# A change to a kernel

A Trainium2 kernel in raw Bass. Each change is traced through the code before it is run; then its result is given, and at the end why.

## The inputs

From the reference program:

~~~python
kernel_name = 'mk_cond_seq_d1_seqx_r4_e9ce3f'
~~~

The reference program's inputs, by name, type and shape:

~~~text
x: float32 [2, 1024, 288]
cond_1152: float32 [2, 288]
L0_cond_w_adaln: float32 [288, 1728]
L0_cond_b_adaln: float32 [1728]
L0_cond_w_qkv: float32 [288, 864]
L0_cond_b_qkv: float32 [864]
L0_cond_w_proj: float32 [288, 288]
L0_cond_b_proj: float32 [288]
L0_cond_w_gate: float32 [288, 4]
L0_cond_w1: float32 [4, 288, 1152]
L0_cond_b1: float32 [4, 1152]
L0_cond_w2: float32 [4, 1152, 288]
L0_cond_b2: float32 [4, 288]
~~~

## The kernel

This version passes the check below. Parts that the changes do not touch are left out, as marked.

~~~python
import math
from contextlib import ExitStack
import concourse.bass as bass
from concourse import mybir
ALU = mybir.AluOpType
ACT = mybir.ActivationFunctionType
AX = mybir.AxisListType
F32 = mybir.dt.float32
F32R = mybir.dt.float32r
F16 = mybir.dt.float16
I32 = mybir.dt.int32
U32 = mybir.dt.uint32
P = 128
B, N, C = 2, 1024, 288
T = B * N
NT = T // P
NH, HD = 16, 18
# ... lines 18 to 20 left out
NG = NH // GH
GG = B * NG
GC = GH * HD
HALF = N // 2
KT = N // P
QT = HALF // P
# ... lines 27 to 46 left out
def split_weights(eng, hi, lo, raw, done):
# ... lines 48 to 51 left out
    for i, q in enumerate((1, 3)):
        s = slice(q * HP, q * HP + REM)
# ... lines 54 to 61 left out
def rounds(*stages, extra=None):
    for r in range(min(0, *(d for d, _ in stages)), NT + max(d for d, _ in stages)):
# ... lines 64 to 68 left out
def build_kernel(nc, x, cond, w_adaln, b_adaln, w_qkv, b_qkv, w_proj, b_proj, w_gate, w1, b1, w2, b2, out):
    outer = ExitStack()
    def sb(stack, name, shape, dt=F32):
        return stack.enter_context(nc.sbuf_tensor(name, shape, dt))
    def far(stack, name, shape, dt=F32):
        return stack.enter_context(nc.sbuf_tensor(name, shape, dt, side="right"))
    def pb(stack, name, shape, dt=F32):
# ... lines 76 to 82 left out
    with outer:
# ... lines 84 to 99 left out
        with before_experts:
# ... lines 101 to 103 left out
            with setup_and_attention:
                v_aug = sb(setup_and_attention, "v_aug", [P, NT, NH, HA])
                wqk = (sb(setup_and_attention, "wqk_raw", [P, 3, 2, GC]),
                       sb(setup_and_attention, "wqk_hi", [P, 3, 2, GH, HP], F32R),
                       sb(setup_and_attention, "wqk_lo", [P, 2, 2, GH, HP], F32R),
                       sb(setup_and_attention, "bqk", [P, GG, 2]),
                       sem(setup_and_attention, "w_ld"), sem(setup_and_attention, "w_split"),
                       sem(setup_and_attention, "bias_ld"))
                heads = HeadParts(nc, sb, sem, setup_and_attention, x_hi, x_lo, wqk)
                late.stage_in(heads.parts)
                setup(nc, sb, pb, sem, xt, cond, w_adaln, b_adaln, w_qkv, b_qkv, x_hi, x_lo, mod_late, g_mlp, ident,
                      half_neg, v_aug, wqk, heads, outputs_in.tiles)
                late.projection_weights(far, before_experts)
                attention(nc, sb, pb, sem, w_qkv, ident, v_aug, wqk, heads, o_dram, late, outputs_in, mod_late)
# ... lines 118 to 137 left out
class LateWeights:
# ... lines 139 to 197 left out
    def store_expert_biases(self, eng):
        eng.wait_ge(self.tail_ld, 48)
        eng.wait_ge(self.eb_ok, 2)
        for e in range(NE):
            s = slice(e * HT, (e + 1) * HT)
# ... lines 203 to 207 left out
    def load_tail_chunk(self, eng, i):
        c = slice(i * C, (i + 1) * C)
# ... lines 210 to 220 left out
    def store_tail_chunk(self, eng, i):
        c = slice(i * C, (i + 1) * C)
# ... lines 223 to 256 left out
    def load_piece(self, eng, e, i):
# ... lines 258 to 261 left out
        if i < 3:
            c = slice(i * self.PIECE, (i + 1) * self.PIECE)
# ... lines 264 to 268 left out
        else:
            r = slice((i - 3) * self.PIECE, (i - 2) * self.PIECE)
            eng.dma_start(buf[:, :, 0:C], self.w2[e, r].rearrange("(k p) n -> p k n", p=P))\
               .then_inc(self.piece_ld[i % 2], 16)
    def piece(self, e, i):
        (w1s, w2s), raw = self.places[e], self.raw(e, i)
        if i < 3:
            c = slice(i * self.PIECE, (i + 1) * self.PIECE)
            hi, lo = (w[:, :, c] for w in w1s)
        else:
            r = slice(3 * (i - 3), 3 * (i - 2))
# ... lines 280 to 284 left out
    def piece_high(self, act, e, i):
        raw, hi, _ = self.piece(e, i)
# ... lines 287 to 293 left out
    def split_piece(self, pool, e, i):
        raw, hi, _ = self.piece(e, i)
# ... lines 296 to 306 left out
def split_group_weights(eng, wqk, g):
    wqk_raw, wqk_hi, wqk_lo, _, w_ld, w_split, _ = wqk
# ... lines 309 to 315 left out
    for i, q in enumerate((1, 3)):
        r = slice(q * HP, q * HP + REM)
# ... lines 318 to 320 left out
class HeadParts:
    Q_LO, Q_HI, K_HI, K_LO = range(4)
    BLOCK = 64
    MAX_ROW = 3 * HD
# ... lines 325 to 337 left out
    def ones_rows(self, pool, i):
        for hh in range(2):
            s = slice(hh * self.BLOCK + HP, (hh + 1) * self.BLOCK)
            pool.memset(f32(self.stacks[i][s, :, 1]), 1.0).then_inc(self.ones_ok, 1)
            pool.wait_ge(self.ones_ok, 2 * i + hh + 1)
    def products(self, g, a, half, bank, some=slice(0, len(PRODUCTS))):
# ... lines 344 to 366 left out
    def load_stack(self, eng, g, some=range(GH)):
        eng.wait_ge(self.parts_ok, self.parts_count(g, 3))
        eng.wait_ge(self.ones_ok, 2 * min(g + 1, self.STACKS))
        kinds = (slice(self.Q_HI, self.K_HI + 1), slice(self.Q_HI, self.K_LO + 1, 2), slice(self.Q_LO, self.K_HI + 1, 2))
        for h in some:
            for q, kind in enumerate(kinds):
                row = (h % 2) * self.BLOCK + q * HD
# ... lines 374 to 376 left out
def setup(nc, sb, pb, sem, xt, cond, w_adaln, b_adaln, w_qkv, b_qkv, x_hi, x_lo, mod_late, g_mlp, ident, half_neg, v_aug,
          wqk, heads, h):
# ... lines 379 to 381 left out
    with ctx:
# ... lines 383 to 436 left out
        def _(sp):
            for b in range(B):
                sp.dma_start(cond_t[:, :, b], cond[b].rearrange("(k p) -> p k", p=KC)).then_inc(cond_ld, 16)
            for part, cols in enumerate((slice(0, EARLY), slice(EARLY, MOD))):
# ... lines 441 to 457 left out
            heads.load_stack(sp, 0, (0, 1))
        @block.gpsimd
        def _(pool):
# ... lines 461 to 472 left out
            for i in range(2):
                heads.ones_rows(pool, i)
            def roots(b):
                s = slice(b * KT, (b + 1) * KT)
# ... lines 477 to 485 left out
            def first_group(r):
# ... lines 487 to 491 left out
                if r - 2 in UNITS_AT:
                    heads.low(pool, 0, UNITS_AT.index(r - 2))
            rounds((2, add_shift), extra=first_group)
        @block.scalar
        def _(act):
# ... lines 497 to 514 left out
            def first_group(r):
                if r - 1 in UNITS_AT:
# ... lines 517 to 519 left out
                    heads.high(act, 0, u, mod_ps[u % 2])
                    heads.whole(act, 0, u, mod_ps[u % 2])
            rounds((5, high_part), (3, remainder), (0, normalise), extra=first_group)
            heads.load_stack(act, 0, (2, 3))
        @block.vector
        def _(dve):
# ... lines 526 to 543 left out
            def variances(b):
                s = slice(b * KT, (b + 1) * KT)
                dve.wait_ge(mv_ok, (b + 1) * KT)
                nc.vector.tensor_scalar(veps[:, s], mv[:, s, 1], LN_EPS, None, ALU.add).then_inc(veps_ok, 1)
            def shifts(b):
                s = slice(b * KT, (b + 1) * KT)
# ... lines 550 to 570 left out
            def scale(t):
                dve.wait_ge(xn_ok, t + 1)
                if t >= 2:
                    dve.wait_ge(h_ok, t - 1)
                nc.vector.tensor_tensor(xm[:, t % 2], xn[:, t % 2], mod_early[:, t // KT, SC_MSA:SC_MSA + C],
                                        ALU.mult).then_inc(xm_ok, 1)
            def low_parts(t):
                s = slice(t * P, (t + 1) * P)
                dve.wait_ge(hi_ok, t + 1)
                nc.vector.tensor_tensor(x_lo[:, :, s], t_ps[t % 3][:, 0:2], f32(x_hi[:, 0:2, s]), ALU.subtract)
                nc.vector.tensor_tensor(x_hi[2 * HP:P, 2, s], t_ps[t % 3][2 * HP:P, 2], f32(x_hi[2 * HP:P, 2, s]),
                                        ALU.subtract).then_inc(lo_ok, 1)
            def values(t):
                dve.wait_ge(v_mm, t + 1)
                nc.vector.tensor_tensor(v_aug[:, t, :, 0:HD], v_ps[t % 2][:, 0:C].rearrange("p (h d) -> p h d", d=HD),
                                        bv[:].rearrange("p (h d) -> p h d", d=HD), ALU.add).then_inc(v_ok, 1)
            def beside(r):
                if 2 * B + r < len(MOD_BLOCKS):
                    modulation(2 * B + r)
                for i in (2 * r, 2 * r + 1):
                    if i < KT:
                        tile_stats(KT + i)
                    if 0 <= i - 2 < KT:
                        tile_moments(KT + i - 2)
                if r == 5:
                    variances(1)
                if r == 6:
                    shifts(1)
            rounds((12, values), (6, low_parts), (1, scale), extra=beside)
        @block.tensor
        def _(pe):
            def modulation(i):
                b, j = MOD_BLOCKS[i]
                if i in (0, 2 * B):
                    pe.wait_ge(wa_ld[i // (2 * B)], 32)
                if i >= 3:
                    pe.wait_ge(mod_ok, i - 2)
                for k in range(KN):
                    rows = slice(0, KC + (k == KN - 1))
                    mm = nc.tensor.matmul(mod_ps[i % 3][:, 0:C], silu_b[rows, k, b], wa[rows, k, j * C:(j + 1) * C],
                                          start=(k == 0), stop=(k == KN - 1))
                mm.then_inc(mod_mm, 1)
            pe.wait_ge(silu_ok, KN + 1)
            for i in range(2 * B):
                modulation(i)
            pe.wait_ge(const_ok, 3)
            pe.wait_ge(wv_ok, 4)
            def transposes(t):
                pe.wait_ge(rem_ok, t + 1)
                if t >= 3:
                    pe.wait_ge(lo_ok, t - 2)
                for k in range(3):
                    mm = nc.tensor.transpose(t_ps[t % 3][:, k], h[:, t % 4, k * P:(k + 1) * P], ident[:])
                mm.then_inc(t_ok, 1)
            def values(t):
                pe.wait_ge(lo_ok, t + 1)
                if t >= 2:
                    pe.wait_ge(v_ok, t - 1)
                for i, (xs, xk, ws, wk) in enumerate(PRODUCTS):
                    mm = nc.tensor.matmul(v_ps[t % 2][:, 0:C], (x_hi, x_lo)[xs][:, xk, t * P:(t + 1) * P],
                                          (wv_hi, wv_lo)[ws][:, wk], start=(i == 0), stop=(i == 6))
                mm.then_inc(v_mm, 1)
            def beside(r):
                if 2 * B + r < len(MOD_BLOCKS):
                    modulation(2 * B + r)
                if r in UNITS_AT:
                    u = UNITS_AT.index(r)
                    if u == 0:
                        pe.wait_ge(w_split, 4)
                        pe.wait_ge(mod_ok, len(MOD_BLOCKS))
                    if u >= 2:
                        pe.wait_ge(heads.proj_ok, u - 1)
                    pe.wait_ge(lo_ok, QT * (u // 2 + 1))
                    heads.multiply(0, u, mod_ps[u % 2])
            rounds((11, values), (4, transposes), extra=beside)
STEPS = 2 * KT
PAIRS = GH // 2
BLOCKS = 2 * GH * QT
PAIR_BLOCKS = 2
S_BANKS = 3
# ... lines 651 to 656 stand in the diff
    return UNITS + before + GH * st + h + sum(st > at for at in PROJ_AT if g + 2 < GG)
def proj_item(g, u):
    return u if g == 1 else score_item(g - 2, PROJ_AT[u], GH - 1) + 1
class MaxPlan:
    def __init__(self):
        self.lead, self.steps, self.last = [], [[] for _ in range(STEPS * GG)], []
        self.rows_at, self.out_at, self.count, self.block = {}, {}, 0, 0
        self.maxima(self.lead, BLOCKS)
        self.turn(self.lead, "rows", 0)
        self.maxima(self.lead, AHEAD)
        due = []
        for t, items in enumerate(self.steps):
            g, st = t // STEPS, t % STEPS
            begun = self.block // BLOCKS
            self.maxima(items, AHEAD + RATE * t + 2)
            for turn in due:
                self.turn(items, "rows", turn)
            if st == KT + 2:
                self.turn(items, "out", 2 * g)
            if st == 2 and g >= 1:
                self.turn(items, "out", 2 * g - 1)
# ... lines 678 to 683 stand in the diff
            if self.block + n > upto:
                break
            items.append((self.count, "max", self.block // BLOCKS, self.block % BLOCKS, n))
            self.block, self.count = self.block + n, self.count + 1
    def turn(self, items, kind, turn):
        (self.rows_at if kind == "rows" else self.out_at)[turn] = self.count
        items.append((self.count, kind, turn, 0, 0))
        self.count += 1
def attention(nc, sb, pb, sem, w_qkv, ident, v_aug, wqk, heads, o_dram, late, outputs_in, mod_late):
    ctx = ExitStack()
    with ctx:
        wqk_raw, _, _, _, w_ld, w_split, _ = wqk
        proj_mm, parts_ok, stack_ld = heads.proj_mm, heads.parts_ok, heads.stack_ld
        heads.stacks.append(sb(ctx, "stack2", [P, 2, 2, 2, HALF], F32R))
        stack = heads.stacks
        negmax = sb(ctx, "negmax", [P, 2, BLOCKS])
        rowmax = sb(ctx, "rowmax", [P, 2, GH * QT])
        rows_hi = sb(ctx, "rows_hi", [GH * QT, 2, P], F32R)
        rows_lo = sb(ctx, "rows_lo", [GH * QT, 2, P], F32R)
        probs = sb(ctx, "probs", [P, 2, GH, HALF])
        o_sb = sb(ctx, "o_sb", [P, 2, HALF])
        rsum = sb(ctx, "rsum", [P, 2, QT * GH])
        o_norm = sb(ctx, "o_norm", [P, 2, QT * GH, HD])
        late.tail_buffers(sb, ctx)
        s_ps = [pb(ctx, f"s_ps{i}", [P, HALF]) for i in range(S_BANKS)]
        m_ps = [pb(ctx, f"m_ps{i}", [P, 2, HALF]) for i in range(2)]
        o_ps = pb(ctx, "o_ps", [P, HALF])
        zero_ok = sem(ctx, "zero_ok")
        max_mm = sem(ctx, "max_mm")
        max_free = sem(ctx, "max_free")
        rowmax_ok = sem(ctx, "rowmax_ok")
        rows_step = sem(ctx, "rows_step")
        rows_ld = [[sem(ctx, f"rows_ld{i}_{j}") for j in range(PAIRS)] for i in range(2)]
        slot_mm = sem(ctx, "slot_mm")
        slot_free = sem(ctx, "slot_free")
        pv_free = sem(ctx, "pv_free")
        o_evac = sem(ctx, "o_evac")
        rsum_ok = sem(ctx, "rsum_ok")
        out_st = outputs_in.stored
        plan = MaxPlan()
        def max_bank(n):
            return m_ps[n % 2][:, 0]
        block = ctx.enter_context(nc.Block())
        @block.sync
        def _(sp):
            def load_w(g):
                if g < GG:
                    sp.wait_ge(w_split, 4 * g)
                    load_group_weights(sp, w_qkv, wqk_raw, w_ld, g)
            def load_stack(g):
                if g >= heads.STACKS:
                    sp.wait_ge(slot_mm, score_item(g - heads.STACKS, STEPS - 1, GH - 1) + 1)
                heads.load_stack(sp, g)
            def load_rows_of_max(g, half):
                sp.wait_ge(max_free, 2 + plan.rows_at[2 * g + half] + 1)
                for j in range(PAIRS):
                    for part, rows in enumerate((rows_hi, rows_lo)):
                        for hh in range(2):
                            row = hh * heads.BLOCK + heads.MAX_ROW + part
                            r = slice((hh * PAIRS + j) * QT, (hh * PAIRS + j + 1) * QT)
                            sp.dma_start(f32(stack[g % heads.STACKS][row:row + 1, j, 0, half])
                                         .rearrange("a (t n) -> a t n", t=QT),
                                         f32(rows[r, half]))\
                              .then_inc(rows_ld[half][j], 16)
            def store(g, half):
                sp.wait_ge(max_free, 2 + plan.out_at[2 * g + half] + 1)
                c = (g % NG) * GC
                sp.dma_start(o_dram[g // NG, half, :, :, c:c + GC],
                             o_norm[:, half].rearrange("p (t h) d -> p t (h d)", h=GH)).then_inc(out_st[half], 16)
            load_w(2)
            load_rows_of_max(0, 0)
            heads.load_stack(sp, 1, (2, 3))
            for g in range(GG):
                load_w(g + 3)
                if g >= 1:
                    store(g - 1, 1)
                load_rows_of_max(g, 1)
                if g == 1:
                    late.load_tails(sp)
                if g == 2:
# ... lines 764 to 768 left out
                if g == GG - 2:
                    for h in range(GH):
                        sp.wait_ge(stack_ld[h], 48 * GG)
# ... lines 772 to 774 left out
                if g == GG - 1:
# ... lines 776 to 778 left out
                if g + 1 < GG:
                    load_rows_of_max(g + 1, 0)
                if g + 2 < GG:
                    load_stack(g + 2)
                if g == GG - 2:
                    for i in (2, 3):
                        late.load_piece(sp, 0, i)
            for half in range(2):
                sp.wait_ge(out_st[half], 16 * (GG - 1))
            for t in range(outputs_in.BUFS):
                outputs_in.load(sp, t)
            store(GG - 1, 1)
        @block.gpsimd
        def _(pool):
            def split_w(g):
                if g < GG:
# ... lines 795 to 799 left out
            def parts(g, u):
                half, a = u // 2, u % 2
                hi, lo = ((heads.Q_HI, heads.Q_LO), (heads.K_HI, heads.K_LO))[a]
# ... lines 803 to 806 left out
                nc.gpsimd.tensor_copy(heads.parts[:, hi, half], heads.proj_f[:, u % 2]).then_inc(parts_ok, 1)
                pool.wait_ge(parts_ok, heads.parts_count(g, u) - 1)
                nc.gpsimd.tensor_tensor(heads.parts[:, lo, half], heads.proj_f[:, u % 2],
                                        f32(heads.parts[:, hi, half]), ALU.subtract).then_inc(parts_ok, 1)
            split_w(1)
            late.clear_bias_rows(nc.gpsimd)
            for g in range(1, GG):
# ... lines 814 to 816 left out
                if g == 1:
                    heads.ones_rows(pool, 2)
# ... lines 819 to 822 left out
            pool.wait_ge(slot_mm, proj_item(GG - 1, UNITS - 1) + 1)
# ... lines 824 to 827 left out
        def _(act):
            act.sem_inc(slot_free, S_BANKS)
            def project(g, u):
                k = proj_item(g, u)
                act.wait_ge(slot_mm, k + 1)
                act.wait_ge(parts_ok, heads.parts_count(g, u) - 4)
                nc.scalar.activation(heads.proj_f[:, u % 2], s_ps[k % S_BANKS][:], ACT.Identity,
                                     bias=wqk[3][:, g, u % 2:u % 2 + 1]).then_inc(slot_free, 1)
            def exponential(g, st, h):
                k = score_item(g, st, h)
                act.wait_ge(slot_mm, k + 1)
                if h == 0:
                    act.wait_ge(pv_free, 16 * g + st + 1)
                nc.scalar.activation(probs[:, st % 2, h], s_ps[k % S_BANKS][:], ACT.Exp, scale=SCALE)\
                  .then_inc(slot_free, 1)
            def out_of_bank(turn):
                act.wait_ge(pv_free, 2 + KT * (turn + 1))
                if turn >= 2:
                    act.wait_ge(max_mm, plan.out_at[turn - 2] + 1)
# ... lines 847 to 849 left out
            heads.load_stack(act, 1, (0, 1))
            for g in range(GG):
                for st in range(STEPS):
                    for h in range(GH):
                        exponential(g, st, h)
                    if st == 0 and g >= 1:
                        out_of_bank(2 * g - 1)
                    if st == KT:
                        out_of_bank(2 * g)
                    if st in PROJ_AT and g + 2 < GG:
                        project(g + 2, PROJ_AT.index(st))
            out_of_bank(2 * GG - 1)
        @block.vector
        def _(dve):
            nc.vector.memset(o_ps[:], 0.0).then_inc(zero_ok, 1)
            dve.sem_inc(max_free, 2)
            def maxima(n, turn, first, count):
                half = turn % 2
                dve.wait_ge(max_mm, n + 1)
                nc.vector.tensor_reduce(negmax[:, half, first:first + count], m_ps[n % 2][:], AX.X, ALU.max, negate=True)\
                  .then_inc(max_free, 1)
                if first + count == BLOCKS:
                    dve.wait_ge(max_free, 2 + n + 1)
# ... lines 873 to 875 left out
            def rows(n, turn):
# ... lines 877 to 884 left out
                nc.vector.tensor_tensor(rows_lo[:, half], bank[0:GH * QT, 0:P], f32(rows_hi[:, half]),
                                        ALU.subtract).then_inc(max_free, 1)
            def normalise(n, turn):
# ... lines 888 to 892 left out
                if g >= 1:
                    dve.wait_ge(out_st[half], 16 * g)
                nc.vector.tensor_tensor(o_norm[:, half], o[:, :, 0:HD],
                                        rsum[:, half].unsqueeze(2).broadcast_to([P, QT * GH, HD]),
                                        ALU.mult).then_inc(max_free, 1)
            def item(n, kind, turn, first, count):
                if kind == "max":
                    maxima(n, turn, first, count)
                elif kind == "rows":
                    rows(n, turn)
                else:
                    normalise(n, turn)
            for items in (plan.lead, *plan.steps, plan.last):
                for it in items:
                    item(*it)
        @block.tensor
        def _(pe):
            pe.sem_inc(pv_free, 2)
            def project(g, u, some):
                k = proj_item(g, u)
                if some.start == 0:
                    if u == 0:
                        pe.wait_ge(w_split, 4 * (g + 1))
                    pe.wait_ge(slot_free, k + 1)
                mm = heads.products(g, u % 2, u // 2, s_ps[k % S_BANKS][:], some)
                if some.stop == len(PRODUCTS):
                    mm.then_inc(slot_mm, 1)
            def maxima(n, turn, first, count):
                g, half = turn // 2, turn % 2
                s = g % heads.STACKS
                pe.wait_ge(max_free, n + 1)
                for i in range(count):
                    if half == 0 and (first + i) % (BLOCKS // PAIRS) == 0:
                        for hh in range(2):
                            pe.wait_ge(stack_ld[2 * ((first + i) // (BLOCKS // PAIRS)) + hh], 48 * (g + 1))
                    hh, kh, qt, j = ((first + i) % 2, (first + i) // 2 % 2, (first + i) // 4 % QT,
                                     (first + i) // (4 * QT))
                    r = slice(hh * heads.BLOCK, hh * heads.BLOCK + heads.MAX_ROW)
                    mm = nc.tensor.matmul(m_ps[n % 2][:, i], stack[s][r, j, 0, half, qt * P:(qt + 1) * P], stack[s][r, j, 1, kh],
                                          start=True, stop=True)
                mm.then_inc(max_mm, 1)
            def rows(n, turn):
                pe.wait_ge(max_free, n + 1)
                pe.wait_ge(rowmax_ok, turn + 1)
                nc.tensor.transpose(max_bank(n)[0:GH * QT, 0:P], rowmax[:, turn % 2], ident[:]).then_inc(max_mm, 1)
            def outputs(n, turn):
                pe.wait_ge(max_free, n + 1)
                pe.wait_ge(o_evac, turn + 1)
                for t in range(QT):
                    mm = nc.tensor.transpose(max_bank(n)[:, t * P:(t + 1) * P], o_sb[:, turn % 2, t * P:(t + 1) * P],
                                             ident[:])
                mm.then_inc(max_mm, 1)
            def item(n, kind, turn, first, count):
                if kind == "max":
                    maxima(n, turn, first, count)
                elif kind == "rows":
                    rows(n, turn)
                else:
                    outputs(n, turn)
            def scores(g, st, j):
                half, kt, s = st // KT, st % KT, g % heads.STACKS
                if kt == 0:
                    pe.wait_ge(rows_ld[half][j], 64 * (g + 1))
                for hh in range(2):
                    k = score_item(g, st, 2 * j + hh)
                    pe.wait_ge(slot_free, k + 1)
                    r = slice(hh * heads.BLOCK, hh * heads.BLOCK + heads.MAX_ROW + 2)
                    nc.tensor.matmul(s_ps[k % S_BANKS][:], stack[s][r, j, 1, kt // QT, (kt % QT) * P:(kt % QT + 1) * P],
                                     stack[s][r, j, 0, half], start=True, stop=True).then_inc(slot_mm, 1)
            def values(g, st):
                half, kt = st // KT, st % KT
                pe.wait_ge(slot_free, S_BANKS + score_item(g, st, GH - 1) + 1)
                if kt == 0:
                    n = 2 * g + half
                    if n == 0:
                        pe.wait_ge(zero_ok, 1)
                    else:
                        pe.wait_ge(o_evac, n)
                tile = (g // NG) * KT + kt
                for h in range(GH):
# ... lines 973 to 978 stand in the diff
                    unit, second = divmod(i - 3, 2)
                    project(1, unit, slice(4, len(PRODUCTS)) if second else slice(0, 4))
            for g in range(GG):
                for st in range(STEPS):
                    items = plan.steps[STEPS * g + st]
                    scores(g, st, 0)
                    for it in items[:1]:
                        item(*it)
                    if st >= 1:
                        values(g, st - 1)
                    elif g >= 1:
                        values(g - 1, STEPS - 1)
# ... lines 991 to 996 stand in the diff
                    for it in items[2:]:
# ... lines 998 to 1006 stand in the diff
    QUAD = P // HP
    PIECES_FROM = 11
    with ctx:
        o_in = outputs_in.tiles
        sb(ctx, "place1", [P, EXPERT_WORDS], F32R)
        late.w_raw = sb(ctx, "w_raw1", [P, 2, 3, late.PIECE])
        x_t = sb(ctx, "x2_t", [P, 2, QUAD, 3, P])
        gate_t = sb(ctx, "gate_t", [P, 2, P])
        x_in = sb(ctx, "xr", [P, DEEP, C])
        ot_hi = sb(ctx, "ot_hi", [P, 3, 3, P], F32R)
        ot_lo = sb(ctx, "ot_lo", [P, 3, 2, P], F32R)
        x1 = sb(ctx, "x1", [P, DEEP, C])
        stats = sb(ctx, "stats2", [P, 2, 6])
        mv = sb(ctx, "mv2", [P, 4, 2])
        veps = sb(ctx, "veps2", [P, NT])
        rstd = sb(ctx, "rstd2", [P, NT])
        xc = sb(ctx, "xc", [P, 3, C])
        xs = sb(ctx, "xs", [P, 3, C])
        h = sb(ctx, "h2", [P, 4, 3 * P])
        to_ps = [pb(ctx, f"to_ps{i}", [P, 3, P]) for i in range(3)]
        y_ps = [pb(ctx, f"y_ps{i}", [P, 512]) for i in range(2)]
        tx_ps = [pb(ctx, f"tx_ps{i}", [P, 3, P]) for i in range(2)]
        quad_ps, back_ps = gate_bank[:, 0:P], gate_bank[:, P:2 * P]
        xr_ld = [sem(ctx, f"xr_ld{i}") for i in range(DEEP)]
        xn_st = [sem(ctx, f"xn_st{i}") for i in range(4)]
        h_one = sem(ctx, "h_one")
        orem_ok = sem(ctx, "orem_ok")
        to_mm = sem(ctx, "to_mm")
        ohi_ok = sem(ctx, "ohi_ok")
        olo_ok = sem(ctx, "olo_ok")
        y_mm = sem(ctx, "y_mm")
        x1_ok = sem(ctx, "x1_ok")
        stat_ok = sem(ctx, "stat_ok2")
        mv_ok = sem(ctx, "mv_ok2")
        veps_ok = sem(ctx, "veps_ok2")
        rstd_ok = sem(ctx, "rstd_ok2")
        xc_ok = sem(ctx, "xc_ok")
        xs_ok = sem(ctx, "xs_ok")
        h_ok = sem(ctx, "h_ok2")
        rem_ok = sem(ctx, "rem_ok2")
        tx_mm = sem(ctx, "tx_mm")
        xt_ok = sem(ctx, "xt_ok2")
        quad_mm = sem(ctx, "quad_mm")
        quad_ok = sem(ctx, "quad_ok")
        block = ctx.enter_context(nc.Block())
        @block.sync
        def _(sp):
            def load(t):
                if t >= 4:
                    sp.wait_ge(to_mm, t - 3)
                    if t == KT:
                        for half in range(2):
                            sp.wait_ge(outputs_in.stored[half], 16 * GG)
                    outputs_in.load(sp, t)
            def load_x(t):
                if t >= DEEP:
                    sp.wait_ge(x1_ok, t - DEEP + 1)
                sp.dma_start(x_in[:, t % DEEP], xt[:, t]).then_inc(xr_ld[t % DEEP], 16)
            def store(t):
                sp.wait_ge(x1_ok, t + 1)
                sp.dma_start(ot[:, t], x1[:, t % DEEP]).then_inc(x1_st[t % DEEP], 16)
            def store_row(t):
                sp.wait_ge(rem_ok, t + 1)
                sp.dma_start(xn_dram[:, t], h[:, t % 4]).then_inc(xn_st[t % 4], 16)
            def piece(r):
                i, odd = divmod(r - PIECES_FROM, 2)
                if odd == 0 and 0 <= i < late.PIECES:
                    late.load_piece(sp, 1, i)
            rounds((13, store_row), (8, store), (2, load_x), (-2, load), extra=piece)
            for i in range(DEEP):
                sp.wait_ge(x1_st[i], 16 * len(range(i, NT, DEEP)))
            for i in range(4):
                sp.wait_ge(xn_st[i], 16 * NT // 4)
        @block.gpsimd
        def _(pool):
            nc.gpsimd.memset(h[:, :, C + 2 * REM:C + 2 * REM + 2], 1.0).then_inc(h_one, 1)
            nc.gpsimd.memset(h[:, :, C + 2 * REM + 2:3 * P], 0.0).then_inc(h_one, 1)
            def root(t):
                pool.wait_ge(veps_ok, t + 1)
                nc.gpsimd.tensor_tensor(rstd[:, t:t + 1], veps[:, t:t + 1], half_neg[:, t:t + 1], ALU.pow)\
# ... lines 1087 to 1100 left out
        def _(act):
# ... lines 1102 to 1135 left out
        def _(dve):
# ... lines 1137 to 1177 left out
        def _(pe):
# ... lines 1179 to 1227 left out
def mixture(nc, sb, pb, sem, out, xn_dram, g_mlp, ident, gate_bank, logits, late, weights, add_st):
# ... lines 1229 to 1236 left out
    with ctx:
# ... lines 1238 to 1251 left out
        with routing:
# ... lines 1253 to 1272 left out
            count = routing_buffer("r_count", [NE])
# ... lines 1274 to 1358 left out
        def _(sp):
# ... lines 1360 to 1366 left out
        def _(pool):
# ... lines 1368 to 1432 left out
        def _(act):
# ... lines 1434 to 1471 left out
        def _(dve):
# ... lines 1473 to 1476 left out
            for i in range(NE):
                for js, beat in ((slice(0, i), ALU.is_gt), (slice(i + 1, NE), ALU.is_ge)):
# ... lines 1479 to 1493 left out
            nc.vector.tensor_reduce(count[:], chosen[:], AX.X, ALU.add).then_inc(count_ok, 1)
# ... lines 1495 to 1604 left out
            def x_low(j):
                rem = slice(2 * HP, BIAS_AT)
# ... lines 1607 to 1610 left out
            def hidden_low(j):
                for c in range(UP):
                    s = slice(3 * c, 3 * (c + 1))
# ... lines 1614 to 1644 left out
        def _(pe):
# ... lines 1646 to 1648 left out
            nc.tensor.matmul(counts[:, 0:NE], before[:], count[:], start=True, stop=True)
            nc.tensor.matmul(counts[:, NE:2 * NE], ones[:], count[:], start=True, stop=True).then_inc(count_mm, 1)
# ... lines 1651 to 1734 left out
~~~

## The check

Each version is built for the chip and then run in the instruction-level simulator with its race detector on. The run must end, and the outputs must be finite and agree with the reference within bounds. A version can fail by a data race, a semaphore race, a deadlock, NaN or inf, wrong values, a read of memory that it has not written, or a refusal by the build. The simulator fills memory that was never written with NaN and refuses most reads of bytes that still belong to an earlier tile.

## Change 1, to the kernel above

~~~diff
--- before.py
+++ after.py
@@ -651,6 +651,7 @@
 AHEAD = 44
 RATE = 4
 PROJ_AT = (1, 4, 7, 10)
+WARM_FROM = 6
 UNITS = len(PROJ_AT)
 def score_item(g, st, h):
     before = sum(GH * STEPS + UNITS * (i + 2 < GG) for i in range(g))
@@ -678,6 +679,7 @@
             self.maxima(items, AHEAD + RATE * (t + 1))
             due = range(begun, self.block // BLOCKS)
         self.turn(self.last, "out", 2 * GG - 1)
+        self.last_max = max(it[0] for items in self.steps for it in items if it[1] == "max")
     def maxima(self, items, upto):
         while self.block < min(upto, 2 * GG * BLOCKS):
             n = PAIR_BLOCKS
@@ -973,6 +975,12 @@
                     mm = nc.tensor.matmul(o_ps[h * HP:h * HP + HA], v_aug[:, tile, (g % NG) * GH + h],
                                           probs[:, st % 2, h], start=(kt == 0), stop=(kt == KT - 1))
                 mm.then_inc(pv_free, 1)
+            def warm(count):
+                for _ in range(count):
+                    for hh in range(2):
+                        r = slice(hh * heads.BLOCK, hh * heads.BLOCK + heads.MAX_ROW)
+                        nc.tensor.matmul(m_ps[hh][:, 1], stack[0][r, 0, 0, 0, 0:P], stack[0][r, 0, 1, 0], start=True,
+                                         stop=True)
             for i, it in enumerate(plan.lead):
                 item(*it)
                 if 3 <= i < 3 + 2 * UNITS:
@@ -991,6 +999,9 @@
                     scores(g, st, 1)
                     for it in items[1:2]:
                         item(*it)
+                    if g == GG - 1 and st >= WARM_FROM:
+                        pe.wait_ge(max_free, 2 + plan.last_max + 1)
+                        warm(1)
                     unit = PROJ_AT.index(st) if st in PROJ_AT and g + 2 < GG else None
                     if unit is not None:
                         project(g + 2, unit, slice(0, 4))
@@ -998,9 +1009,12 @@
                         item(*it)
                     if unit is not None:
                         project(g + 2, unit, slice(4, len(PRODUCTS)))
+            warm(4)
             values(GG - 1, STEPS - 1)
+            warm(6)
             for it in plan.last:
                 item(*it)
+            warm(8)
 def between(nc, sb, pb, sem, xt, ot, outputs_in, mod_late, ident, half_neg, xn_dram, gate_bank, logits, late, x1_st):
     ctx = ExitStack()
     DEEP = X1_BUFS
~~~

### Trace

1. The hunks, in order.
 - Hunk 1: constant `WARM_FROM = 6`.
 - Hunk 2: `self.last_max`, the largest item number of kind "max" in `plan.steps`.
 - Hunk 3: `warm(count)`, which per trip issues two matmuls into `m_ps[0][:, 1]` and `m_ps[1][:, 1]`. They read `stack[0]`, partitions 0:54 and 64:118, and carry no increment.
 - Hunk 4: in group `GG - 1` from step 6 on, a wait on `max_free` and `warm(1)`.
 - Hunk 5: `warm(4)`, `warm(6)` and `warm(8)` around the last values and last item.

2. Sizes. KT = 8, QT = 4 and STEPS = 16. The layout of `heads.BLOCK = 64`, `h % 2` and `h * HP` on 128 partitions gives HP = 32 and GH = 4, so GG = 8, PAIRS = 2, BLOCKS = 32. `MAX_ROW` = 54. `m_ps[i]` is [128, 2, 512] fp32, 4 KiB, two banks each. With three `s_ps` and one `o_ps` that makes 8 banks. Index `[:, 1]` is exactly one bank.

3. The plan by hand. Lead: 16 max items (0 to 15), rows 0 as item 16, then 6 more max items up to block 44. Each step adds 4 blocks, two max items. Step t ends at block 48 + 4t, so t = 0 ends at 48, a middle one, t = 60, at 288, and 512 is reached at t = 116, which is g = 7, st = 4. Before the last max item stand 255 max items, rows 0 to 14 (15 items) and outs 0 to 13 (14 items), so `last_max` = 284. At t = 116 `due` is [15], so rows 15 is item 285 at st = 5. Out 14 is item 286 at st = 10. Out 15 is item 287 in `plan.last`. The tuples hold the count at index 0 and the kind at index 1, as the generator expects.

4. Can a warm matmul overwrite a maximum still being read? DVE reads both banks with `m_ps[n % 2][:]` and then increments `max_free`. The new wait is for 2 + 284 + 1 = 287. The start value is 2 and each item adds one from DVE, so 287 means items 0 to 284 are done. The last max reads of `m_ps[0]` (item 284) and of `m_ps[1]` (an earlier max item) are both finished. That wait orders the first warm write, and the later calls follow it in the same PE stream.

5. Could warm collide with rows 15 or outs 14 and 15, which are read after that wait? PE writes them through `max_bank(n)`, which is `m_ps[n % 2][:, 0]`. In `rows` DVE reads `bank[0:GH * QT, 0:P]`; the definition of `bank` and of `o` in `normalise` are left out, but PE puts that data in bank 0 only, at most 512 columns. Warm writes index 1. The Trainium skill's PSUM page places collisions and the zero region per bank and quadrant, so a `start=True` in bank 1 neither collides with a read of bank 0 nor clears its bits. `o_ps`, whose accumulation is open across most of the warm calls, is another bank again.

6. Row tiles. The same page warns of two TensorE writes from different row tiles into one bank. Warm with hh = 0 (partitions 0:54) always goes to `m_ps[0][:, 1]`, and hh = 1 (64:118) always to `m_ps[1][:, 1]`. Each bank sees a single row tile among the warm writes. The older maxima put hh = i into index i, so bank `m_ps[0][:, 1]` was last written from tile 64. Its DVE read, and so that write, has completed by the wait of step 4. No pair overlaps.

7. Does the new wait deadlock? PE issued item 284 at st = 4, and at st = 5 item 285 makes PE wait `rowmax_ok` ≥ 16. DVE waits `max_free` ≥ 2 + n + 1 for its last block before the row maximum, whose lines are left out apart from that wait. So 287 is reached before PE gets past st = 5, and at st = 6 the wait is already met. DVE reaches item 284 without anything PE would issue from st = 6 on. It closes without a cycle. The only printed incrementer after the initial 2 is DVE in item order, so the count has one source.

8. Operands. `stack[0][r, 0, 0, 0, 0:P]` and `stack[0][r, 0, 1, 0]` are the shapes of `maxima` with j = 0, half = 0, qt = 0 and kh = 0: 54 partitions, 128 stationary columns, 512 moving, F32R, start partitions 0 and 64. Output is [128, 512] fp32, one bank. This is legal for TensorE by the one-bank rule.

9. Who wrote those bytes? Three stacks rotate (`ones_rows` for 0, 1 and then 2, with one appended), so `stack[0]` serves groups 0, 3 and 6, and group 7 uses `stack[1]`. `load_stack` fills rows q * 18 for q = 0 to 2, all 54. PE's `maxima` for group 6 waited for 336 on each `stack_ld`, and group 7 waited for 384. So the group 6 data has landed.

10. Is anything still writing `stack[0]` during group 7? `load_rows_of_max(6, half)` writes rows 54, 55, 118 and 119, outside 0:54 and 64:118. The last `load_stack` on `sp` is for group 7, at g = 5. `outputs_in.load` writes tiles allocated outside the stacks. The late pieces are staged in `heads.parts` by `late.stage_in(heads.parts)`. Lines 772 to 774 and 776 to 778 are left out; no printed line sends them to a stack.

11. The unsignalled tail. `warm(8)` ends PE's stream with no increment. Could a buffer of `between` reuse the bytes of `stack[0]` while these matmuls still read? That depends on the end of `nc.Block()`. The printed code shows what this end must supply: `setup` finishes with DVE `values(15)` writing `v_aug[:, 15]`, for which its PE waits only up to `v_ok` ≥ 14, and attention's PE reads `v_aug` with no wait on `v_ok`. Compute completion is therefore ordered by the block boundary. The code adds explicit end waits for DMAs, as with `x1_st` and `xn_st`. Under that boundary `warm(8)` is done before a new tensor takes its bytes. PSUM banks taken over by `to_ps` are likewise behind it.

12. Position among neighbours. `warm(4)` precedes `values(7, 15)`, which still waits for `slot_free`. `warm(6)` precedes item 287, which waits for `max_free` ≥ 288 and `o_evac` ≥ 16. Warm consumes no slot and increments neither `max_mm` nor `pv_free`, so all later counts stand. No projection is in progress in group 7, since `g + 2 < GG` is false. The warm results are never read.

13. Weighing. No fault was found. The riskiest access is the first write to `m_ps[0][:, 1]` at g = 7, st = 6, against DVE's last two-bank reduction, closed by `pe.wait_ge(max_free, 2 + plan.last_max + 1)`. What remains open is small: the left-out late loads and the block boundary behind `warm(8)`. The version is expected to pass.

Verdict before the run: it passes the check (chance of passing: 93 in 100).

### Result

The version passed the check. It also gave the right result on a Trainium2 chip.

## Why change 1 passed

A near version read memory that it had not written, or went out of bounds:

~~~text
RuntimeError: Attempt to read data for sbuf tensor stack0 (id: 21) accessed memory that's partially uninitialized
~~~

From that version to this one:

~~~diff
--- before.py
+++ after.py
@@ -976,7 +976,10 @@
                                           probs[:, st % 2, h], start=(kt == 0), stop=(kt == KT - 1))
                 mm.then_inc(pv_free, 1)
-            def warm(i, count):
+            def warm(count):
                 for _ in range(count):
-                    nc.tensor.matmul(m_ps[i][:, 1], stack[0][:, 0, 0, 0, 0:P], stack[0][:, 0, 1, 0], start=True, stop=True)
+                    for hh in range(2):
+                        r = slice(hh * heads.BLOCK, hh * heads.BLOCK + heads.MAX_ROW)
+                        nc.tensor.matmul(m_ps[hh][:, 1], stack[0][r, 0, 0, 0, 0:P], stack[0][r, 0, 1, 0], start=True,
+                                         stop=True)
             for i, it in enumerate(plan.lead):
                 item(*it)
@@ -999,5 +1002,5 @@
                     if g == GG - 1 and st >= WARM_FROM:
                         pe.wait_ge(max_free, 2 + plan.last_max + 1)
-                        warm(st % 2, 1)
+                        warm(1)
                     unit = PROJ_AT.index(st) if st in PROJ_AT and g + 2 < GG else None
                     if unit is not None:
@@ -1007,10 +1010,10 @@
                     if unit is not None:
                         project(g + 2, unit, slice(4, len(PRODUCTS)))
-            warm(0, 4)
+            warm(4)
             values(GG - 1, STEPS - 1)
-            warm(1, 6)
+            warm(6)
             for it in plan.last:
                 item(*it)
-            warm(0, 8)
+            warm(8)
 def between(nc, sb, pb, sem, xt, ot, outputs_in, mod_late, ident, half_neg, xn_dram, gate_bank, logits, late, x1_st):
     ctx = ExitStack()
~~~

The riskiest point is which partitions of `stack[0]` the new matmuls read. Each 64-partition block holds 54 product rows (`MAX_ROW = 3 * HD`), and `load_rows_of_max` adds rows 54 and 55 on the query side, index 0. `ones_rows` fills partitions 32:64 and 96:128 only at index 1, the key side. No printed line writes query partitions 56:64 and 120:128.

The near version read `stack[0][:, 0, 0, 0, 0:P]`, all 128 partitions, and the message calls `stack0` "partially uninitialized". It names no operand; the query side is the likely one. The new `r = slice(hh * heads.BLOCK, hh * heads.BLOCK + heads.MAX_ROW)` stops at 54 and 118, the range that `maxima` already reads.

The deciding rule, no read of unwritten bytes, comes from the check and the message. The written ranges come from the code.

The writes hold separately. `pe.wait_ge(max_free, 2 + plan.last_max + 1)` requires 287, so DVE has finished item 284, the last two-bank reduction. Later transposes use index 0 and the warm matmuls index 1. The skill's PSUM page puts collisions and the zero region per bank and quadrant, so `start=True` there does not disturb them or `o_ps`.

The trace in hindsight. The forecast was right. Step 9 decided it, with step 8: the reads span 54 rows per block, all filled by the stack loads. Neither says that query rows 56:64 and 120:128 are unwritten, the gap that the near version met. The counts of steps 3, 4 and 7 recount correctly: 255 + 15 + 14 = 284, and the wait needs 287.

Step 9 rests partly on the left-out destination lines of `load_stack`, step 10 on the left-out late loads, step 5 on the unseen `bank` and `o`, and step 11 infers the block boundary's ordering. The passing runs on simulator and chip agree with these but isolate none of them.

To carry over. When filler matmuls reuse an existing operand, compare their partition range with what is written for each side of that tensor. Here the key side is filled through the padding and the query side is not.
